# A change to a kernel

A Trainium2 kernel in raw Bass. Each change is traced through the code before it is run; then its result is given, and at the end why.

## The inputs

From the reference program:

~~~python
kernel_name = 'mk_perceiver_d1_seqx_r8_8704a6'
~~~

The reference program's inputs, by name, type and shape:

~~~text
x: float32 [1, 64, 256]
ctx_2048: float32 [1, 6272, 256]
L0_xattn_Wq: float32 [256, 256]
L0_xattn_Wk: float32 [256, 256]
L0_xattn_Wv: float32 [256, 256]
L0_attn_wq_codes: float32 [256, 2048]
L0_attn_wq_scales: float32 [8, 2048]
L0_attn_bq: float32 [2048]
L0_attn_wk_codes: float32 [256, 2048]
L0_attn_wk_scales: float32 [8, 2048]
L0_attn_bk: float32 [2048]
L0_attn_wv_codes: float32 [256, 2048]
L0_attn_wv_scales: float32 [8, 2048]
L0_attn_bv: float32 [2048]
L0_attn_wo_codes: float32 [2048, 256]
L0_attn_wo_scales: float32 [64, 256]
L0_attn_bo: float32 [256]
L0_ffn_gate_w: float32 [8, 256]
L0_ffn_gate_bias: float32 [8]
L0_ffn_shared_gw: float32 [704, 256]
L0_ffn_shared_dw: float32 [256, 352]
L0_ffn_up_w: float32 [8, 352, 256]
L0_ffn_down_w: float32 [8, 256, 176]
~~~

## The kernel

This version passes the check below. Parts that the changes do not touch are left out, as marked.

~~~python
from contextlib import ExitStack
import concourse.bass as bass
from concourse import mybir
F32 = mybir.dt.float32
F32R = mybir.dt.float32r
F16 = mybir.dt.float16
U32 = mybir.dt.uint32
ACT = mybir.ActivationFunctionType
ALU = mybir.AluOpType
AX_X = mybir.AxisListType.X
P = 128
N = 64
D = 256
DC = D // P
M = 6272
T = M // P
XH, XD = 32, 8
PAIRS = XH // 2
TERMS = 3
ROWS = TERMS * XD
RT = P // 2
PR = 2 * ROWS
KC = PAIRS * RT // P
VW = XD + 1
CT = 32
CG = P // CT
TRIO = 3
GROUPS = ((0, 0, TRIO), (TRIO * CG, TRIO, TRIO), (2 * TRIO * CG, 2 * TRIO, 2))
POS = XH // CG
HALF = N * XH // 2
SH, SD = 16, 128
HJ = SH // 2
HB = HJ // 2
FEAT = SH * SD
QB = 32
WS = 1024
RING = 2
NSL = DC * FEAT // WS
NB = D // QB
NQKV = 3 * NSL
UNITS = 4 * NSL
E, TOPK, H, HS = 8, 2, 176, 352
HC = H // 2
NR = E // 2 + 1
HID = NR * H
NK = -(-HID // P)
HR = HID - (NK - 1) * P
U = 8
PROJ, KV, TR, PV = 5, 4, 3, -1
FIRST, LAST = -(PROJ + 1), T - PV
HEAD = KV
LOOP0 = 1 - PV
ITERS = (T - PROJ - 1 - LOOP0) // U
LOOP1 = LOOP0 + ITERS * U
LAG = 7
LEAD, DEQ0, DEQ = 4, 0, 3
LN_EPS, RMS_EPS = 1e-5, 1e-6
class Tile:
    def __init__(self, i, c):
        self.i, self.c = i, c
    def ahead(self, k):
        return Tile(self.i, self.c + k)
    def exists(self):
        return self.i is not None or 0 <= self.c < T
    def slot(self, n):
        return self.c % n
    def count(self, per=1, plus=0):
        at = per * self.c + plus
        if self.i is None:
            return at if at > 0 else None
        return self.i * (U * per) + at
    def landed(self):
        n = (self.c // 4 + 1) * 16
        return n if self.i is None else self.i * (16 * U // 4) + n
def steps(engine, body, after):
    for c in range(FIRST, LOOP0):
        body(Tile(None, c))
        if c in after:
            after[c]()
    with engine.Fori(0, ITERS) as i:
        for j in range(U):
            body(Tile(i, LOOP0 + j))
    for c in range(LOOP1, LAST + 1):
        body(Tile(None, c))
def wait(engine, semaphore, count):
    if count is not None:
        engine.wait_ge(semaphore, count)
def perceiver(nc, x, ctx_t, xwq, xwkv, codes, scales, wo_scales, qkv_bias, bo, gate_w, gate_bias,
              up_w, down_w, eye, expert_ids, pair_heads, out):
    with ExitStack() as stack:
        def sb(name, shape, dt=F32):
            return stack.enter_context(nc.sbuf_tensor(name, shape, dt))
        def sem(name):
            return stack.enter_context(nc.semaphore(name))
        once = {}
        def ready(name):
            if name not in once:
                once[name] = sem(name)
            return once[name]
        ident = sb("ident", [P, P])
        ident16 = sb("ident16", [P, P], F16)
        iota = sb("iota", [P, E])
        eps_ln = sb("eps_ln", [P, 1])
        eps_rms = sb("eps_rms", [P, 1])
        twins = sb("twins", [P, DC, N])
        minus = sb("minus", [P, P])
        x_sb = sb("x_sb", [P, P])
        wq_sb = sb("wq_sb", [P, DC, D])
        wkv_f = sb("wkv_f", [P, DC, 2 * D])
        wkv_hi = sb("wkv_hi", [P, DC, 2 * D], F32R)
        wkv_lo = sb("wkv_lo", [P, DC, 2 * D], F32R)
        w_all = sb("w_all", [P, 4 * NSL, WS])
        s_ring = sb("s_ring", [P, RING, WS])
# ... lines 114 to 118 left out
        dn_sb = sb("dn_sb", [P, NK, 2, D])
        ctx_f = sb("ctx_f", [P, 4, DC, P])
        ctx_hi = sb("ctx_hi", [P, 2, DC, P], F32R)
        ctx_lo = sb("ctx_lo", [P, 2, DC, P], F32R)
        k_sq = sb("k_sq", [P, 2, D])
        k_ss = sb("k_ss", [P, 2, XH])
        k_ln = sb("k_ln", [P, 2, XH])
        k_r = sb("k_r", [P, 2, XH])
        k_n = sb("k_n", [P, 2, D])
        k12 = sb("k12", [P, 4, PAIRS, RT], F16)
        v_sb = sb("v_sb", [P, 8, XH, VW])
        kT = sb("kT", [P, 4, KC, P], F16)
        q_blk = sb("q_blk", [P, KC, 2, N], F16)
        blk_mask = sb("blk_mask", [P, 2])
        zeros = sb("zeros", [P, 512], F16)
        room = sb("room", [P, 4 * HALF])
        probs = room[:, 0:4 * HALF].rearrange("p (s h n) -> p s h n", s=2, h=2)
        hT = sb("hT", [P, DC, N])
        row_sum = sb("row_sum", [P, 1])
        spread = sb("spread", [P, P])
        bn = sb("bn", [P, 6])
        mv = sb("mv", [P, 2])
        mv_twin = sb("mv_twin", [P, 2])
        var = sb("var", [P, 4])
        rs = sb("rs", [P, 4])
        q_f = sb("q_f", [N, D])
        q_sq = sb("q_sq", [N, D])
        q_ss = sb("q_ss", [N, 3, XH])
        q_n = sb("q_n", [N, D])
        q_room = sb("q_room", [N, PAIRS, RT], F16)
        o_sb = sb("o_sb", [P, POS, N])
        o_den = sb("o_den", [P, XH // DC])
        o_cat = sb("o_cat", [P, XH // DC, XD])
        x1 = sb("x1", [P, P])
        x1b = sb("x1b", [P, P])
        x2 = sb("x2", [P, P])
        qk_sb = room[:, 0:FEAT].rearrange("p (w s n) -> p w s n", w=2, s=2)
        v_tok = room[:, FEAT:FEAT + 1024]
        pT = room[:, 3072:3584].rearrange("p (i m) -> p i m", m=P)
        s_p = room[:, 3584:4096].rearrange("p (i b k) -> p i b k", b=2, k=N)
        qkT = kT[:].rearrange("p s c m -> p (s c m)").bitcast(F32).rearrange(
            "p (w j b n) -> p w j b n", w=2, j=HJ, b=2)
# ... lines 161 to 174 left out
        g_we = sb("g_we", [P, E // 2])
        sig, act_g = (room[:, k * HID:(k + 1) * HID].rearrange("p (r n) -> p r n", n=H) for k in range(2))
        hid = room[:, 2 * HID:3 * HID]
        heT = room[:, 3 * HID:3 * HID + NK * P].rearrange("p (i m) -> p i m", m=P)
        ps = stack.enter_context(nc.psum_tensor("ps", [P, 8, 512], F32))
        ps_scores = [ps[:, 0:2, :], ps[:, 2:4, :]]
        ps_kv = [ps[:, 4, :], ps[:, 5, :]]
        ps_o = [ps[:, 6, 0:2 * TRIO * N], ps[:, 7, 0:2 * N]]
        ps_oT = ps[:, 0, 0:XH // DC * VW].rearrange("p (r v) -> p r v", v=VW)
# ... lines 184 to 193 left out
        ctx_hi_done, ctx_lo_done = sem("ctx_hi_done"), sem("ctx_lo_done")
        kv_mm, sq_done, ss_done = sem("kv_mm"), sem("sq_done"), sem("ss_done")
        ln_done, r_done, kn_done = sem("ln_done"), sem("r_done"), sem("kn_done")
        k1_done, k2_done, v_done = sem("k1_done"), sem("k2_done"), sem("v_done")
        keys_in = [sem(f"keys_in{k}") for k in range(4)]
        scores_mm, exp_done, pv_done = sem("scores_mm"), sem("exp_done"), sem("pv_done")
# ... lines 200 to 210 left out
        def key_parts(tile):
            return k12[:, tile.slot(4), :, 0:PR].rearrange("p r (h a d) -> p r h a d", h=2, a=TERMS)
        def key_part(tile, a):
            return key_parts(tile)[:, :, :, a, :]
        block = stack.enter_context(nc.Block())
        @block.sync
        def _(sp):
            sp.dma_start(x_sb[:], x).then_inc(ready("x_in"), 16)
            sp.dma_start(wkv_f[:, 1], xwkv[:, 1]).then_inc(ready("wkv_in1"), 16)
            def load(t):
                if t >= 4:
                    sp.wait_ge(ctx_hi_done, t - 3)
                    sp.wait_ge(ctx_lo_done, t - 3)
                sp.dma_start(ctx_f[:, t % 4], ctx_t[t]).then_inc(ctx_in[t % 4], 16)
            def turn(t):
                sp.wait_ge(k2_done, t + 1)
                if t >= 4:
                    sp.wait_ge(scores_mm, 2 * t - 6)
                rows = k12[:, t % 4].rearrange("p r w -> p (r w)")
                sp.dma_start_transpose(kT[:, t % 4], rows).then_inc(keys_in[t % 4], 16)
            def load_codes(u):
                sp.dma_start(w_all[:, u], codes[:, u]).then_inc(codes_in[u % RING], 16)
            def load_scales(u):
                sp.wait_ge(ring_free[u % RING], u // RING + 1)
                if u < NQKV:
                    sp.dma_start(s_ring[:, u % RING, 0:512], scales[u].unsqueeze(1).to_broadcast(
                        [NB, P // NB, 512])).then_inc(scales_in[u % RING], 16)
                else:
                    sp.dma_start(s_ring[:, u % RING], wo_scales[u - NQKV].unsqueeze(0).to_broadcast(
                        [QB, P // QB, WS])).then_inc(scales_in[u % RING], 16)
            def load_experts():
                for r in range(NR):
                    sp.dma_start(up_sb[:, :, r], up_w[:, :, r]).then_inc(ready("up_in"), 16)
                sp.dma_start(dn_sb[:], down_w).then_inc(ready("down_in"), 16)
# ... lines 245 to 249 left out
            for t in range(2, T + LAG):
                if t >= LAG:
                    turn(t - LAG)
                if t < T:
                    load(t)
                u, piece = divmod(t - LEAD, DEQ)
                if 0 <= u < UNITS and piece == 0:
                    load_codes(u)
                if 0 <= u < UNITS and piece == 1:
                    load_scales(u)
                if 2 <= t < 2 + len(small):
                    dst, src = small[t - 2]
                    sp.dma_start(dst, src).then_inc(ready("small_in"), 16)
# ... lines 263 to 267 left out
        def _(pool):
            pool.memset(zeros[:], 0.0).then_inc(ready("zeros"), 1)
            pool.memset(q_room[:, :, PR:RT], 0.0).then_inc(ready("pads"), 1)
            pool.memset(k12[:, :, :, PR:RT], 0.0).then_inc(ready("pads"), 1)
            pool.memset(v_sb[:, :, :, XD], 1.0).then_inc(ready("v_ones"), 1)
            for k in range(RING):
                pool.memset(s_ring[0:1, k, 0:1], 0.0).then_inc(ring_free[k], 1)
# ... lines 275 to 280 left out
            def dequantise(u):
                pool.wait_ge(codes_in[u % RING], (u // RING + 1) * 16)
                pool.wait_ge(scales_in[u % RING], (u // RING + 1) * 16)
                if u < NQKV:
                    w = w_all[:, u].rearrange("p (c n) -> p c n", c=DC)
                    s = s_ring[:, u % RING, 0:512].unsqueeze(1).to_broadcast([P, DC, 512])
                else:
                    w, s = w_all[:, u], s_ring[:, u % RING]
                nc.gpsimd.tensor_tensor(w, w, s, ALU.mult).then_inc(ring_free[u % RING], 1)
            def second_part(keys):
                wait(pool, k1_done, keys.count(plus=1))
                nc.gpsimd.tensor_tensor(
                    key_part(keys, 2),
                    k_n[:, keys.slot(2)].rearrange("p (r h d) -> p r h d", h=2, d=XD),
                    key_part(keys, 0), ALU.subtract).then_inc(k2_done, 1)
            for c in range(FIRST, LAST + 1):
                t = Tile(None, c)
                split, keys = t.ahead(PROJ + 1), t.ahead(TR)
                if keys.exists() and c < 0:
                    second_part(keys)
                if split.exists():
                    wait(pool, ctx_hi_done, split.count(plus=1))
                    nc.gpsimd.tensor_tensor(ctx_lo[:, split.slot(2)], ctx_f[:, split.slot(4)],
                                            ctx_hi[:, split.slot(2)].bitcast(F32),
                                            ALU.subtract).then_inc(ctx_lo_done, 1)
                if keys.exists() and c >= 0:
                    second_part(keys)
                u, piece = divmod(c - DEQ0, DEQ)
                if 0 <= u < UNITS and piece == 0:
                    dequantise(u)
        def layernorm_act(act, name):
            act.wait_ge(ready(name + "_var"), 5)
            nc.scalar.activation(rs[:, 0:1], var[:, 2:3], ACT.Ln, bias=eps_ln[:], scale=0.25).then_inc(
                ready(name + "_ln"), 1)
            act.wait_ge(ready(name + "_ln"), 1)
            nc.scalar.activation(rs[:, 1:2], rs[:, 0:1], ACT.Exp, scale=-0.5).then_inc(ready(name + "_r"), 1)
        @block.scalar
        def _(act):
            nc.scalar.preload_act_table_set("natural_log_exp_and_others")
            act.dma_start(ident[:], eye).then_inc(ready("eye_in"), 16)
            act.dma_start(wkv_f[:, 0], xwkv[:, 0]).then_inc(ready("wkv_in0"), 16)
            act.dma_start(ctx_f[:, 0], ctx_t[0]).then_inc(ctx_in[0], 16)
            def rounded_weights(c):
                act.wait_ge(ready(f"wkv_in{c}"), 16)
                nc.scalar.activation(wkv_hi[:, c], wkv_f[:, c], ACT.Copy).then_inc(ready(f"wkv_hi{c}"), 1)
            rounded_weights(0)
            act.wait_ge(ctx_in[0], 16)
            nc.scalar.activation(ctx_hi[:, 0], ctx_f[:, 0], ACT.Copy).then_inc(ctx_hi_done, 1)
            rounded_weights(1)
            act.wait_ge(ready("eps_set"), 2)
            layernorm_act(act, "ln1")
            def queries_copied():
                act.wait_ge(ready("q_mm"), 1)
                act.wait_ge(ready("ln1_scale"), 1)
                nc.scalar.activation(q_f[:], ps[0:N, 0, 0:D], ACT.Copy, scale=rs[0:N, 3:4]).then_inc(
                    ready("q_copied"), 1)
                act.wait_ge(ready("q_copied"), 1)
                nc.scalar.activation(q_sq[:], q_f[:], ACT.Square).then_inc(ready("q_sq"), 1)
            def queries_rms():
                act.wait_ge(ready("q_ss"), 1)
                nc.scalar.activation(q_ss[:, 1], q_ss[:, 0], ACT.Ln, bias=eps_rms[0:N],
                                     scale=1.0 / XD).then_inc(ready("q_ln"), 1)
                act.wait_ge(ready("q_ln"), 1)
                nc.scalar.activation(q_ss[:, 2], q_ss[:, 1], ACT.Exp, scale=-0.5).then_inc(ready("q_r"), 1)
            def exps(t, half):
                wait(act, scores_mm, t.count(2, half + 1))
                wait(act, pv_done, t.count(2, half - 3))
                nc.scalar.activation(probs[:, t.slot(2), half], ps_scores[half].rearrange("p b n -> p (b n)"),
                                     ACT.Exp).then_inc(exp_done, 1)
            def step(t):
                if t.exists():
                    exps(t, 0)
                r = t.ahead(KV)
                if r.exists():
                    a = r.slot(2)
                    wait(act, kv_mm, r.count(plus=1))
                    wait(act, ss_done, r.count(plus=-1))
                    nc.scalar.activation(k_sq[:, a], ps_kv[a][:, 0:D], ACT.Square).then_inc(sq_done, 1)
                if r.i is None and r.c == 1:
                    queries_rms()
                if r.i is None and 0 <= r.c < HEAD:
                    nc.scalar.activation(v_sb[:, r.slot(8), :, 0:XD], ps_kv[r.slot(2)][:, D:2 * D].rearrange("p (h d) -> p h d", d=XD),
                                         ACT.Copy).then_inc(v_done, 1)
                if t.exists():
                    exps(t, 1)
                if r.exists():
                    wait(act, ss_done, r.count(plus=1))
                    nc.scalar.activation(k_ln[:, a], k_ss[:, a], ACT.Ln, bias=eps_rms[:],
                                         scale=1.0 / XD).then_inc(ln_done, 1)
                    wait(act, ln_done, r.count(plus=1))
                    wait(act, kn_done, r.count(plus=-1))
                    nc.scalar.activation(k_r[:, a], k_ln[:, a], ACT.Exp, scale=-0.5).then_inc(r_done, 1)
            steps(act, step, {-4: queries_copied})
            act.wait_ge(pv_done, 2 * T)
            nc.scalar.activation(o_sb[:, 2 * TRIO:POS].rearrange("p a n -> p (a n)"), ps_o[1], ACT.Copy).then_inc(
                ready("o_pairs"), 1)
            layernorm_act(act, "ln2")
            act.wait_ge(ready("ln2_scale"), 1)
            for s in range(2):
                act.wait_ge(qk_mm, 2 * s + 1)
                nc.scalar.activation(qk_sb[:, 0, s], ps_qk[0][s], ACT.Copy, scale=rs[:, 3:4]).then_inc(q_out, 1)
                act.wait_ge(qk_mm, 2 * s + 2)
                nc.scalar.activation(qk_sb[:, 1, s], ps_qk[1][s], ACT.Copy, scale=rs[:, 3:4]).then_inc(k_out, 1)
            for s in range(2):
                pairs = slice(2 * s, 2 * s + 2)
                act.wait_ge(att_shifted, s + 1)
                nc.scalar.activation(s_p[:, pairs], s_p[:, pairs], ACT.Exp, scale=float(SD) ** -0.5).then_inc(att_exp, 1)
                act.wait_ge(v_mm, s + 1)
                nc.scalar.activation(v_tok[:, s * 512:(s + 1) * 512], ps_v[s], ACT.Copy, scale=rs[:, 3:4]).then_inc(
                    v_out, 1)
                act.wait_ge(pT_mm, s + 1)
# ... lines 392 to 395 left out
            act.wait_ge(ready("ln3_scale"), 1)
            nc.scalar.activation(g_sc[:], ps_gate, ACT.Sigmoid, scale=rs[:, 3:4]).then_inc(ready("gate_scores"), 1)
            def hidden_out(i):
                act.wait_ge(hT_mm, i + 1)
                rows = P if i < NK - 1 else HR
                nc.scalar.activation(heT[0:rows, i], ps_hT[i % 4][0:rows], ACT.Copy).then_inc(hT_out, 1)
            for r in range(NR):
                act.wait_ge(up_mm, r + 1)
                nc.scalar.activation(sig[:, r], ps[:, r, 0:H], ACT.Sigmoid, scale=rs[:, 3:4]).then_inc(sig_done, 1)
            for i in range(NK):
                hidden_out(i)
        def layernorm_dve(dve, name, src):
            nc.vector.tensor_reduce(row_sum[:], src, AX_X, ALU.add).then_inc(ready(name + "_sum"), 1)
            dve.wait_ge(ready(name + "_sum"), 1)
            dve.wait_ge(ready("twins"), 1)
            nc.vector.tensor_scalar(spread[:], twins[:].rearrange("p c n -> p (c n)"), row_sum[:], None,
                                    ALU.mult).then_inc(ready(name + "_spread"), 1)
            st = ready(name + "_stats")
# ... lines 414 to 422 left out
            dve.wait_ge(v, 2)
            nc.vector.tensor_scalar(var[:, 0:1], mv[:, 0:1], mv_twin[:, 0:1], None, ALU.subtract).then_inc(v, 1)
            nc.vector.tensor_scalar(var[:, 1:2], mv[:, 1:2], mv_twin[:, 1:2], 2.0, ALU.add, ALU.mult).then_inc(v, 1)
            dve.wait_ge(v, 4)
# ... lines 427 to 430 left out
        def newton_dve(dve, name):
            newton = ready(name + "_newton")
            dve.wait_ge(ready(name + "_var"), 6)
            dve.wait_ge(ready(name + "_r"), 1)
            nc.vector.tensor_scalar(rs[:, 2:3], var[:, 3:4], rs[:, 1:2], rs[:, 1:2], ALU.mult, ALU.mult).then_inc(
                newton, 1)
            dve.wait_ge(newton, 1)
            nc.vector.tensor_scalar(rs[:, 0:1], rs[:, 2:3], -0.5, 1.5, ALU.mult, ALU.add).then_inc(newton, 1)
            dve.wait_ge(newton, 2)
            nc.vector.tensor_scalar(rs[:, 3:4], rs[:, 0:1], rs[:, 1:2], None, ALU.mult).then_inc(
                ready(name + "_scale"), 1)
        @block.vector
        def _(dve):
            nc.vector.memset(eps_ln[:], LN_EPS).then_inc(ready("eps_set"), 1)
            nc.vector.memset(eps_rms[:], RMS_EPS).then_inc(ready("eps_set"), 1)
            dve.wait_ge(ready("x_in"), 16)
            layernorm_dve(dve, "ln1", x_sb[:])
            for c in range(DC):
                dve.wait_ge(ready(f"wkv_hi{c}"), 1)
                nc.vector.tensor_tensor(wkv_lo[:, c], wkv_f[:, c], wkv_hi[:, c].bitcast(F32), ALU.subtract).then_inc(
                    ready(f"wkv_lo{c}"), 1)
            newton_dve(dve, "ln1")
            qn = q_n[:].rearrange("p (h d) -> p h d", d=XD)
            qp = q_n[:].rearrange("p (r h d) -> p r h d", h=2, d=XD)
            def queries_squared():
                dve.wait_ge(ready("q_sq"), 1)
                nc.vector.tensor_reduce(q_ss[:, 0], q_sq[:].rearrange("p (h d) -> p h d", d=XD), AX_X,
                                        ALU.add).then_inc(ready("q_ss"), 1)
            def queries_split():
                dve.wait_ge(ready("q_r"), 1)
                nc.vector.scalar_tensor_tensor(
                    qn, q_f[:].rearrange("p (h d) -> p h d", d=XD), float(XD) ** -0.5,
                    q_ss[:, 2].unsqueeze(2).to_broadcast([N, XH, XD]), ALU.mult, ALU.mult).then_inc(
                    ready("q_n"), 1)
                dve.wait_ge(ready("q_n"), 1)
                for a in (0, 2):
                    nc.vector.tensor_copy(q_parts[:, :, :, a, :], qp).then_inc(ready("q_parts"), 1)
                dve.wait_ge(ready("q_parts"), 2)
                nc.vector.tensor_tensor(q_parts[:, :, :, 1, :], qp, q_parts[:, :, :, 0, :],
                                        ALU.subtract).then_inc(ready("q_parts"), 1)
            def queries_placed():
                dve.wait_ge(ready("qT_mm"), 1)
                dve.wait_ge(ready("mask_in"), 16)
                q_t = ps[:, 1, :].bitcast(F16)[:, 0:KC * N].rearrange("p (c n) -> p c n", c=KC)
                for s in range(2):
                    nc.vector.tensor_scalar(q_blk[:, :, s], q_t, blk_mask[:, s:s + 1], None,
                                            ALU.mult).then_inc(ready("q_blk"), 1)
            def split_context(t):
                split = t.ahead(PROJ + 1)
                if split.i is None and split.c == 0:
                    return
                if split.exists():
                    a = split.slot(4)
                    n = (split.c // 4 + 1) * 16
                    dve.wait_ge(ctx_in[a], n if split.i is None else split.i * (16 * U // 4) + n)
                    if split.i is None and split.c == 1:
                        dve.wait_ge(ctx_hi_done, 1)
                    wait(dve, kv_mm, split.count(plus=-1))
                    nc.vector.tensor_copy(ctx_hi[:, split.slot(2)], ctx_f[:, a]).then_inc(ctx_hi_done, 1)
            def keys_summed(r):
                wait(dve, sq_done, r.count(plus=1))
                wait(dve, ln_done, r.count(plus=-1))
                nc.vector.tensor_reduce(k_ss[:, r.slot(2)], k_sq[:, r.slot(2)].rearrange(
                    "p (h d) -> p h d", d=XD), AX_X, ALU.add).then_inc(ss_done, 1)
            def values_copied(r):
                wait(dve, kv_mm, r.count(plus=1))
                wait(dve, pv_done, r.count(2, -10))
                if r.i is None and r.c == HEAD:
                    dve.wait_ge(v_done, HEAD)
                nc.vector.tensor_copy(
                    v_sb[:, r.slot(8), :, 0:XD],
                    ps_kv[r.slot(2)][:, D:2 * D].rearrange("p (h d) -> p h d", d=XD)).then_inc(v_done, 1)
            def keys_scaled(r):
                kn = k_n[:, r.slot(2)].rearrange("p (h d) -> p h d", d=XD)
                wait(dve, r_done, r.count(plus=1))
                wait(dve, k2_done, r.count(plus=-1))
                nc.vector.tensor_tensor(
                    kn, ps_kv[r.slot(2)][:, 0:D].rearrange("p (h d) -> p h d", d=XD),
                    k_r[:, r.slot(2)].unsqueeze(2).to_broadcast([P, XH, XD]), ALU.mult).then_inc(kn_done, 1)
                wait(dve, kn_done, r.count(plus=1))
                back = r.ahead(-4)
                if back.exists():
                    dve.wait_ge(keys_in[back.slot(4)], back.landed())
                pairs = k_n[:, r.slot(2)].rearrange("p (r h d) -> p r h d", h=2, d=XD)
                nc.vector.tensor_copy(key_parts(r)[:, :, :, 0:2, :], pairs.unsqueeze(3).to_broadcast(
                    [P, PAIRS, 2, 2, XD])).then_inc(k1_done, 1)
            def step(t):
                r = t.ahead(KV)
                if r.i is None and r.c < HEAD:
                    if r.exists():
                        keys_summed(r)
                    split_context(t)
                    if r.c == 1:
                        queries_split()
                    if r.exists():
                        keys_scaled(r)
                else:
                    split_context(t)
                    if r.exists():
                        keys_summed(r)
                        values_copied(r)
                        keys_scaled(r)
            steps(dve, step, {-4: queries_squared, -3: queries_placed})
            dve.wait_ge(pv_done, 2 * T - 1)
            nc.vector.tensor_copy(o_sb[:, 0:2 * TRIO].rearrange("p a n -> p (a n)"), ps_o[0]).then_inc(
                ready("o_trios"), 1)
            dve.wait_ge(ready("oT_cross"), 1)
            nc.vector.reciprocal(o_den[:], ps_oT[:, :, XD]).then_inc(ready("o_den"), 1)
            dve.wait_ge(ready("o_den"), 1)
            nc.vector.tensor_tensor(o_cat[:], ps_oT[:, :, 0:XD],
                                    o_den[:].unsqueeze(2).to_broadcast([P, XH // DC, XD]), ALU.mult).then_inc(
                ready("o_cat"), 1)
            dve.wait_ge(ready("o_cat"), 1)
            nc.vector.tensor_tensor(x1[:], x_sb[:], o_cat[:].rearrange("p h d -> p (h d)"), ALU.add).then_inc(
                ready("x1"), 1)
            dve.wait_ge(ready("x1"), 1)
            layernorm_dve(dve, "ln2", x1[:])
            newton_dve(dve, "ln2")
            dve.wait_ge(ready("small_in"), 5 * 16)
            nc.vector.tensor_tensor(x1b[:], x1[:], bo_sb[:], ALU.add).then_inc(ready("x1b"), 1)
            def turned(w, s, turned_mm):
                dve.wait_ge(turned_mm, s + 1)
                heads = slice(s * HB, (s + 1) * HB)
                nc.vector.tensor_tensor(
                    qkT[:, w, heads], ps_qkT[w][s].rearrange("p (j b n) -> p j b n", j=HB, b=2),
                    bias_t[:, w].rearrange("p (b j) -> p j b", b=2)[:, heads].unsqueeze(3).to_broadcast([SD, HB, 2, N]),
                    ALU.add).then_inc(biased, 1)
            def shifted(s):
                sc = ps_s[s].rearrange("p (i b k) -> p i b k", i=2, b=2)
                pairs = slice(2 * s, 2 * s + 2)
                dve.wait_ge(att_mm, s + 1)
                nc.vector.tensor_reduce(s_max[:, pairs], sc, AX_X, ALU.max).then_inc(att_max, 1)
                dve.wait_ge(att_max, s + 1)
                nc.vector.tensor_tensor(s_p[:, pairs], sc, s_max[:, pairs].unsqueeze(3).to_broadcast([P, 2, 2, N]),
                                        ALU.subtract).then_inc(att_shifted, 1)
            def normalised(s):
                pairs = slice(2 * s, 2 * s + 2)
                dve.wait_ge(att_exp, s + 1)
                nc.vector.tensor_reduce(s_sum[:, pairs], s_p[:, pairs], AX_X, ALU.add).then_inc(att_sum, 1)
                dve.wait_ge(att_sum, s + 1)
                nc.vector.reciprocal(s_inv[:, pairs], s_sum[:, pairs]).then_inc(att_inv, 1)
                dve.wait_ge(att_inv, s + 1)
                nc.vector.tensor_tensor(s_p[:, pairs], s_p[:, pairs], s_inv[:, pairs].unsqueeze(3).to_broadcast(
                    [P, 2, 2, N]), ALU.mult).then_inc(att_p, 1)
            def values_out(s):
                heads = slice(s * HB, (s + 1) * HB)
                dve.wait_ge(oT_mm, s + 1)
                for b in range(2):
                    nc.vector.tensor_tensor(
                        oT[:, b, heads], ps_oTh[s][b],
                        bias_t[:, 2, b * HJ + s * HB:b * HJ + (s + 1) * HB].unsqueeze(2).to_broadcast([SD, HB, N]),
                        ALU.add).then_inc(oT_out, 1)
# ... lines 583 to 600 left out
            def link(i):
                route[0] += 1
                i.then_inc(r, 1)
                dve.wait_ge(r, route[0])
# ... lines 605 to 632 left out
        def _(pe):
            def turn_centred(name, src, given):
                pe.wait_ge(given, 1)
                nc.tensor.matmul(ps_turned, src, ident[:], start=True, stop=False)
                pe.wait_ge(ready(name + "_spread"), 1)
                pe.wait_ge(ready("minus"), 1)
                nc.tensor.matmul(ps_turned, minus[:], spread[:], start=False, stop=True).then_inc(
                    ready(name + "_hT_mm"), 1)
            def keep_busy(n):
                for _ in range(n):
                    nc.tensor.matmul(ps[:, 3, :], zeros[:, 0:P], zeros[:], start=True, stop=True, skip_group_check=True)
            def contract(dst, rhs, **flags):
                for c in range(DC):
                    last = nc.tensor.matmul(dst, hT[:, c, :], rhs(c), start=(c == 0), stop=(c == DC - 1))
                return last
            pe.wait_ge(ready("zeros"), 1)
            for sums in ps_o:
                nc.tensor.matmul(sums, zeros[:, 0:P], zeros[:, 0:sums.shape[1]], start=True, stop=True,
                                 skip_group_check=True)
            keep_busy(6)
# ... lines 653 to 655 left out
            def queries_mm():
                pe.wait_ge(ready("wq_in"), 16)
                pe.wait_ge(ready("ln1_hT"), 1)
                contract(ps[0:N, 0, 0:D], lambda c: wq_sb[:, c, :]).then_inc(ready("q_mm"), 1)
            def queries_turned():
                pe.wait_ge(ready("q_parts"), 3)
                pe.wait_ge(ready("ident16"), 1)
                pe.wait_ge(ready("pads"), 2)
                flat = q_room[:].rearrange("p r w -> p (r w)")
                for c in range(KC):
                    last = nc.tensor.transpose(ps[:, 1, :].bitcast(F16)[:, c * N:(c + 1) * N],
                                               flat[:, c * P:(c + 1) * P], ident16[0:N, 0:N])
                last.then_inc(ready("qT_mm"), 1)
            def scores(t, half):
                if half == 0:
                    if t.i is None and t.c == 0:
                        pe.wait_ge(ready("q_blk"), 2)
                        pe.wait_ge(ready("v_ones"), 1)
                    pe.wait_ge(keys_in[t.slot(4)], t.landed())
                wait(pe, exp_done, t.count(2, half - 1))
                for k in range(PAIRS // 2):
                    r = half * PAIRS // 2 + k
                    e, at = k % 2, k // 2 * P
                    rows = slice(e * RT, e * RT + PR)
                    last = nc.tensor.matmul(ps_scores[half][:, e, at:at + P], kT[rows, t.slot(4), r // 2],
                                            q_blk[rows, r // 2].rearrange("p h n -> p (h n)"), start=(k < 2),
                                            stop=(k >= PAIRS // 2 - 2), skip_group_check=True)
                last.then_inc(scores_mm, 1)
            def values(t, group):
                first, at, heads = GROUPS[group]
                if group < 2:
                    wait(pe, exp_done, t.count(2, group + 1))
                if group == 0:
                    wait(pe, v_done, t.count(plus=1))
                at = at % (2 * TRIO) * N
                moving = probs[:, t.slot(2)].rearrange("p h n -> p (h n)")
                for j in range(CG):
                    slot = first + heads * j
                    last = nc.tensor.matmul(ps_o[group // 2][CT * j:CT * j + heads * VW, at:at + heads * N],
                                            v_sb[:, t.slot(8), slot:slot + heads].rearrange("p h v -> p (h v)"),
                                            moving[:, slot * N:(slot + heads) * N], start=False, stop=False,
                                            skip_group_check=True)
                if group > 0:
                    last.then_inc(pv_done, 1)
            def step(t):
                pv, kv = t.ahead(PV), t.ahead(PROJ)
                for half in range(2):
                    if t.exists():
                        scores(t, half)
                for group in range(len(GROUPS)):
                    if pv.exists():
                        values(pv, group)
                if kv.exists():
                    wait(pe, ctx_hi_done, kv.count(plus=1))
                    wait(pe, v_done, kv.count(plus=-1))
                    wait(pe, kn_done, kv.count(plus=-1))
                    a = kv.slot(2)
                    for c in range(DC):
                        if kv.i is None and kv.c == 0:
                            pe.wait_ge(ready(f"wkv_hi{c}"), 1)
                        nc.tensor.matmul(ps_kv[a], ctx_hi[:, a, c], wkv_hi[:, c], start=(c == 0), stop=False)
                        if kv.i is None and kv.c == 0:
                            pe.wait_ge(ready(f"wkv_lo{c}"), 1)
                        nc.tensor.matmul(ps_kv[a], ctx_hi[:, a, c], wkv_lo[:, c], start=False, stop=False)
                    wait(pe, ctx_lo_done, kv.count(plus=1))
                    for c in range(DC):
                        last = nc.tensor.matmul(ps_kv[a], ctx_lo[:, a, c], wkv_hi[:, c], start=False, stop=(c == DC - 1))
                    last.then_inc(kv_mm, 1)
            steps(pe, step, {-5: queries_mm, -3: queries_turned})
            pe.wait_ge(ready("o_trios"), 1)
            pick = ident[:].rearrange("p (j v) -> p j v", v=CT)
            for at in range(POS):
                if at == 2 * TRIO:
                    pe.wait_ge(ready("o_pairs"), 1)
                own = at % TRIO * VW
                c, k = divmod(at, CG)
                last = nc.tensor.matmul(ps_oT[c * N:(c + 1) * N, k * CG:(k + 1) * CG], o_sb[:, at],
                                        pick[:, :, own:own + VW], start=True, stop=True, skip_group_check=True)
            last.then_inc(ready("oT_cross"), 1)
            keep_busy(7)
            turn_centred("ln2", x1[:], ready("x1"))
            pe.wait_ge(ready("ln2_hT"), 1)
            for k in range(RING):
                pe.wait_ge(ring_free[k], UNITS // RING + 1)
            def project(dst, w, s):
                for c in range(DC):
                    for b in range(2):
                        last = nc.tensor.matmul(dst[b * N:(b + 1) * N], hT[:, c, :],
                                                w_all[:, 3 * (2 * b + s) + w, c * 512:(c + 1) * 512],
                                                start=(c == 0), stop=(c == DC - 1), skip_group_check=True)
                return last
            def turn_heads(w, s, copied, done):
                pe.wait_ge(copied, s + 1)
                for j in range(HB):
                    last = nc.tensor.transpose(ps_qkT[w][s][:, j * P:(j + 1) * P],
                                               qk_sb[:, w, s, j * SD:(j + 1) * SD], ident[:])
                last.then_inc(done, 1)
            def attend(s):
                pe.wait_ge(biased, 2 * s + 2)
                for j in range(s * HB, (s + 1) * HB):
                    a, i = j % 2, j // 2 % 2
                    for b in range(2):
                        at = (2 * i + b) * N
                        last = nc.tensor.matmul(ps_s[s][a * N:(a + 1) * N, at:at + N], qkT[:, 0, j, b],
                                                qkT[:, 1, j, b], start=True, stop=True, skip_group_check=True)
                last.then_inc(att_mm, 1)
            def turn_probs(s):
                pe.wait_ge(att_p, s + 1)
                for i in range(2):
                    last = nc.tensor.transpose(ps_pT[s][:, i * P:(i + 1) * P],
                                               s_p[:, 2 * s + i].rearrange("p b k -> p (b k)"), ident[:])
                last.then_inc(pT_mm, 1)
            def weigh(s):
                pe.wait_ge(v_out, s + 1)
                pe.wait_ge(pT_out, s + 1)
                for j in range(s * HB, (s + 1) * HB):
                    a, i = j % 2, j // 2
                    for b in range(2):
                        last = nc.tensor.matmul(ps_oTh[s][b][:, j % HB], v_tok[b * N:(b + 1) * N, j * SD:(j + 1) * SD],
                                                pT[b * N:(b + 1) * N, i, a * N:(a + 1) * N], start=True, stop=True,
                                                skip_group_check=True)
                last.then_inc(oT_mm, 1)
            wo = w_all[:, NQKV:].rearrange("p s (h n) -> p (s h) n", n=D)
            def join_heads(s):
                pe.wait_ge(oT_out, 2 * s + 2)
                for j in range(s * HB, (s + 1) * HB):
                    for b in range(2):
                        for c in range(DC):
                            last = nc.tensor.matmul(ps_wo[c * N:(c + 1) * N], oT[:, b, j],
                                                    wo[:, b * HJ + j, c * P:(c + 1) * P], start=(j == 0 and b == 0),
                                                    stop=(j == HJ - 1 and b == 1), skip_group_check=True)
                return last
# ... lines 788 to 810 left out
            for a in range(2):
                for c in range(DC):
                    last = nc.tensor.matmul(ps_gate[a * N:(a + 1) * N], hT[:, c, :], gate_sb[:, c, :],
                                            start=(c == 0), stop=(c == DC - 1), skip_group_check=True)
            last.then_inc(ready("gate_mm"), 1)
            pe.wait_ge(ready("up_in"), NR * 16)
            def go_up(r):
                for c in range(DC):
                    for a in range(2):
                        last = nc.tensor.matmul(ps[a * N:(a + 1) * N, r, 0:2 * H], hT[:, c, :], up_sb[:, c, r, a],
                                                start=(c == 0), stop=(c == DC - 1), skip_group_check=True)
                last.then_inc(up_mm, 1)
            def turn_hidden(i):
                cols = hid[:, i * P:min(HID, (i + 1) * P)]
                pe.wait_ge(hid_done, (min(HID, (i + 1) * P) - 1) // H + 1)
                if i >= 4:
                    pe.wait_ge(hT_out, i - 3)
                nc.tensor.transpose(ps_hT[i % 4][0:cols.shape[1]], cols, ident[:]).then_inc(hT_mm, 1)
            def go_down(i):
                rows = P if i < NK - 1 else HR
                pe.wait_ge(hT_out, i + 1)
                for a in range(2):
                    for c in range(DC):
                        last = nc.tensor.matmul(ps_down[c * N:(c + 1) * N], heT[0:rows, i, a * N:(a + 1) * N],
                                                dn_sb[0:rows, i, a, c * P:(c + 1) * P], start=(i == 0 and a == 0),
                                                stop=(i == NK - 1 and a == 1), skip_group_check=True)
                return last
# ... lines 838 to 848 left out
def kernel(x, ctx_2048, L0_xattn_Wq, L0_xattn_Wk, L0_xattn_Wv, L0_attn_wq_codes, L0_attn_wq_scales,
# ... lines 850 to 856 left out
    def rows(w):
        w = np.asarray(w)
        return w.reshape(NB, DC, P // NB, w.shape[1]).transpose(0, 2, 1, 3).reshape(P, DC, w.shape[1])
    def halves(a):
        a = np.asarray(a)
        return a.reshape(-1, NB, DC, P // NB).transpose(0, 2, 1, 3).reshape(a.shape)
# ... lines 863 to 871 left out
    def v_cols(w):
        w = np.asarray(w)
        return w.reshape(-1, SH, P // QB, QB).transpose(0, 1, 3, 2).reshape(w.shape)
# ... lines 875 to 891 left out
    arrays = {
# ... lines 893 to 908 left out
        "expert_ids": np.tile(np.arange(E, dtype=np.float32), (P, 1)),
# ... lines 910 to 913 left out
    args = [nc.dram_tensor(n, a.shape, mybir.dt.from_np(a.dtype), kind="ExternalInput").ap()
            for n, a in arrays.items()]
    out = nc.dram_tensor("out", (P, P), F32, kind="ExternalOutput").ap()
# ... lines 917 to 921 left out
~~~

## The check

Each version is built for the chip and then run in the instruction-level simulator with its race detector on. The run must end, and the outputs must be finite and agree with the reference within bounds. A version can fail by a data race, a semaphore race, a deadlock, NaN or inf, wrong values, a read of memory that it has not written, or a refusal by the build. The simulator fills memory that was never written with NaN and refuses most reads of bytes that still belong to an earlier tile. The race detector takes semaphore waits and drains, with what follows from them, as order. Queue order serves between TensorE's matmuls and transposes, except in the row-tile case below; on another engine it does not order a compute instruction's write after an earlier compute instruction's read, whatever the distance. It also counts as data races, when nothing orders them, two engines on one PSUM bank and 32-partition quadrant, reads included; two matmuls from different row tiles of one tiling mode into one bank and quadrant; and two Pool instructions in which different Q7 cores both read or both write the same 16 partitions, the cores being counted from each operand's start partition. A wait on an engine's compute instruction covers its earlier compute instructions. Most reads of SBUF or PSUM bytes last written under another tensor's name are refused, padding included.

## Change 1, to the kernel above

~~~diff
--- before.py
+++ after.py
@@ -46,11 +46,11 @@
 NK = -(-HID // P)
 HR = HID - (NK - 1) * P
 U = 8
-PROJ, KV, TR, PV = 5, 4, 3, -1
-FIRST, LAST = -(PROJ + 1), T - PV
-HEAD = KV
-LOOP0 = 1 - PV
-ITERS = (T - PROJ - 1 - LOOP0) // U
+PROJ, KV, TR, PV = 5, 5, 4, -1
+FIRST, LAST = -(PROJ + 2), T - PV
+HEAD = 4
+LOOP0 = 4
+ITERS = (T - PROJ - 2 - LOOP0) // U
 LOOP1 = LOOP0 + ITERS * U
 LAG = 7
 LEAD, DEQ0, DEQ = 4, 0, 3
@@ -64,6 +64,10 @@
         return self.i is not None or 0 <= self.c < T
     def slot(self, n):
         return self.c % n
+    def odd(self):
+        return self.c % 2 == 1
+    def probs_slot(self):
+        return 0 if self.odd() else 1 + self.c // 2 % 2
     def count(self, per=1, plus=0):
         at = per * self.c + plus
         if self.i is None:
@@ -131,8 +135,8 @@
         q_blk = sb("q_blk", [P, KC, 2, N], F16)
         blk_mask = sb("blk_mask", [P, 2])
         zeros = sb("zeros", [P, 512], F16)
-        room = sb("room", [P, 4 * HALF])
-        probs = room[:, 0:4 * HALF].rearrange("p (s h n) -> p s h n", s=2, h=2)
+        room = sb("room", [P, 6 * HALF])
+        probs = room[:].rearrange("p (s h n) -> p s h n", s=3, h=2)
         hT = sb("hT", [P, DC, N])
         row_sum = sb("row_sum", [P, 1])
         spread = sb("spread", [P, P])
@@ -295,17 +299,17 @@
                     key_part(keys, 0), ALU.subtract).then_inc(k2_done, 1)
             for c in range(FIRST, LAST + 1):
                 t = Tile(None, c)
-                split, keys = t.ahead(PROJ + 1), t.ahead(TR)
-                if keys.exists() and c < 0:
+                split, keys = t.ahead(PROJ + 2), t.ahead(TR)
+                if keys.exists() and c < -1:
                     second_part(keys)
                 if split.exists():
                     wait(pool, ctx_hi_done, split.count(plus=1))
                     nc.gpsimd.tensor_tensor(ctx_lo[:, split.slot(2)], ctx_f[:, split.slot(4)],
                                             ctx_hi[:, split.slot(2)].bitcast(F32),
                                             ALU.subtract).then_inc(ctx_lo_done, 1)
-                if keys.exists() and c >= 0:
+                if keys.exists() and c >= -1:
                     second_part(keys)
-                u, piece = divmod(c - DEQ0, DEQ)
+                u, piece = divmod(c + 1 - DEQ0, DEQ)
                 if 0 <= u < UNITS and piece == 0:
                     dequantise(u)
         def layernorm_act(act, name):
@@ -344,33 +348,38 @@
                 nc.scalar.activation(q_ss[:, 2], q_ss[:, 1], ACT.Exp, scale=-0.5).then_inc(ready("q_r"), 1)
             def exps(t, half):
                 wait(act, scores_mm, t.count(2, half + 1))
-                wait(act, pv_done, t.count(2, half - 3))
-                nc.scalar.activation(probs[:, t.slot(2), half], ps_scores[half].rearrange("p b n -> p (b n)"),
+                wait(act, pv_done, t.count(2, half - 3 if t.odd() else half - 7))
+                nc.scalar.activation(probs[:, t.probs_slot(), half], ps_scores[half].rearrange("p b n -> p (b n)"),
                                      ACT.Exp).then_inc(exp_done, 1)
-            def step(t):
-                if t.exists():
-                    exps(t, 0)
-                r = t.ahead(KV)
-                if r.exists():
-                    a = r.slot(2)
-                    wait(act, kv_mm, r.count(plus=1))
-                    wait(act, ss_done, r.count(plus=-1))
-                    nc.scalar.activation(k_sq[:, a], ps_kv[a][:, 0:D], ACT.Square).then_inc(sq_done, 1)
+            def keys_squared(r):
+                wait(act, kv_mm, r.count(plus=1))
+                wait(act, ss_done, r.count(plus=-1))
+                nc.scalar.activation(k_sq[:, r.slot(2)], ps_kv[r.slot(2)][:, 0:D], ACT.Square).then_inc(sq_done, 1)
                 if r.i is None and r.c == 1:
                     queries_rms()
-                if r.i is None and 0 <= r.c < HEAD:
+                if r.i is None and r.c < HEAD:
                     nc.scalar.activation(v_sb[:, r.slot(8), :, 0:XD], ps_kv[r.slot(2)][:, D:2 * D].rearrange("p (h d) -> p h d", d=XD),
                                          ACT.Copy).then_inc(v_done, 1)
-                if t.exists():
-                    exps(t, 1)
+            def keys_rms(r):
+                a = r.slot(2)
+                wait(act, ss_done, r.count(plus=1))
+                nc.scalar.activation(k_ln[:, a], k_ss[:, a], ACT.Ln, bias=eps_rms[:],
+                                     scale=1.0 / XD).then_inc(ln_done, 1)
+                wait(act, ln_done, r.count(plus=1))
+                wait(act, kn_done, r.count(plus=-1))
+                nc.scalar.activation(k_r[:, a], k_ln[:, a], ACT.Exp, scale=-0.5).then_inc(r_done, 1)
+            def step(t):
+                r = t.ahead(KV)
+                if r.exists() and not t.odd():
+                    keys_squared(r)
+                for half in range(2):
+                    if t.exists():
+                        exps(t, half)
+                if r.exists() and t.odd():
+                    keys_squared(r)
                 if r.exists():
-                    wait(act, ss_done, r.count(plus=1))
-                    nc.scalar.activation(k_ln[:, a], k_ss[:, a], ACT.Ln, bias=eps_rms[:],
-                                         scale=1.0 / XD).then_inc(ln_done, 1)
-                    wait(act, ln_done, r.count(plus=1))
-                    wait(act, kn_done, r.count(plus=-1))
-                    nc.scalar.activation(k_r[:, a], k_ln[:, a], ACT.Exp, scale=-0.5).then_inc(r_done, 1)
-            steps(act, step, {-4: queries_copied})
+                    keys_rms(r)
+            steps(act, step, {-5: queries_copied})
             act.wait_ge(pv_done, 2 * T)
             nc.scalar.activation(o_sb[:, 2 * TRIO:POS].rearrange("p a n -> p (a n)"), ps_o[1], ACT.Copy).then_inc(
                 ready("o_pairs"), 1)
@@ -476,7 +485,7 @@
                     nc.vector.tensor_scalar(q_blk[:, :, s], q_t, blk_mask[:, s:s + 1], None,
                                             ALU.mult).then_inc(ready("q_blk"), 1)
             def split_context(t):
-                split = t.ahead(PROJ + 1)
+                split = t.ahead(PROJ + 2)
                 if split.i is None and split.c == 0:
                     return
                 if split.exists():
@@ -494,7 +503,7 @@
                     "p (h d) -> p h d", d=XD), AX_X, ALU.add).then_inc(ss_done, 1)
             def values_copied(r):
                 wait(dve, kv_mm, r.count(plus=1))
-                wait(dve, pv_done, r.count(2, -10))
+                wait(dve, pv_done, r.count(2, -14))
                 if r.i is None and r.c == HEAD:
                     dve.wait_ge(v_done, HEAD)
                 nc.vector.tensor_copy(
@@ -530,7 +539,7 @@
                         keys_summed(r)
                         values_copied(r)
                         keys_scaled(r)
-            steps(dve, step, {-4: queries_squared, -3: queries_placed})
+            steps(dve, step, {-5: queries_squared, -4: queries_placed})
             dve.wait_ge(pv_done, 2 * T - 1)
             nc.vector.tensor_copy(o_sb[:, 0:2 * TRIO].rearrange("p a n -> p (a n)"), ps_o[0]).then_inc(
                 ready("o_trios"), 1)
@@ -688,7 +697,7 @@
                 if group == 0:
                     wait(pe, v_done, t.count(plus=1))
                 at = at % (2 * TRIO) * N
-                moving = probs[:, t.slot(2)].rearrange("p h n -> p (h n)")
+                moving = probs[:, t.probs_slot()].rearrange("p h n -> p (h n)")
                 for j in range(CG):
                     slot = first + heads * j
                     last = nc.tensor.matmul(ps_o[group // 2][CT * j:CT * j + heads * VW, at:at + heads * N],
@@ -697,31 +706,41 @@
                                             skip_group_check=True)
                 if group > 0:
                     last.then_inc(pv_done, 1)
+            def project_context(kv):
+                wait(pe, ctx_hi_done, kv.count(plus=1))
+                wait(pe, v_done, kv.count(plus=-1))
+                wait(pe, kn_done, kv.count(plus=-1))
+                a = kv.slot(2)
+                for c in range(DC):
+                    if kv.i is None and kv.c == 0:
+                        pe.wait_ge(ready(f"wkv_hi{c}"), 1)
+                    nc.tensor.matmul(ps_kv[a], ctx_hi[:, a, c], wkv_hi[:, c], start=(c == 0), stop=False)
+                    if kv.i is None and kv.c == 0:
+                        pe.wait_ge(ready(f"wkv_lo{c}"), 1)
+                    nc.tensor.matmul(ps_kv[a], ctx_hi[:, a, c], wkv_lo[:, c], start=False, stop=False)
+                wait(pe, ctx_lo_done, kv.count(plus=1))
+                for c in range(DC):
+                    last = nc.tensor.matmul(ps_kv[a], ctx_lo[:, a, c], wkv_hi[:, c], start=False, stop=(c == DC - 1))
+                last.then_inc(kv_mm, 1)
             def step(t):
-                pv, kv = t.ahead(PV), t.ahead(PROJ)
-                for half in range(2):
-                    if t.exists():
+                if t.exists():
+                    for half in range(2):
                         scores(t, half)
-                for group in range(len(GROUPS)):
-                    if pv.exists():
-                        values(pv, group)
-                if kv.exists():
-                    wait(pe, ctx_hi_done, kv.count(plus=1))
-                    wait(pe, v_done, kv.count(plus=-1))
-                    wait(pe, kn_done, kv.count(plus=-1))
-                    a = kv.slot(2)
-                    for c in range(DC):
-                        if kv.i is None and kv.c == 0:
-                            pe.wait_ge(ready(f"wkv_hi{c}"), 1)
-                        nc.tensor.matmul(ps_kv[a], ctx_hi[:, a, c], wkv_hi[:, c], start=(c == 0), stop=False)
-                        if kv.i is None and kv.c == 0:
-                            pe.wait_ge(ready(f"wkv_lo{c}"), 1)
-                        nc.tensor.matmul(ps_kv[a], ctx_hi[:, a, c], wkv_lo[:, c], start=False, stop=False)
-                    wait(pe, ctx_lo_done, kv.count(plus=1))
-                    for c in range(DC):
-                        last = nc.tensor.matmul(ps_kv[a], ctx_lo[:, a, c], wkv_hi[:, c], start=False, stop=(c == DC - 1))
-                    last.then_inc(kv_mm, 1)
+                if t.i is None and t.c <= 0:
+                    if t.ahead(PROJ).exists():
+                        project_context(t.ahead(PROJ))
+                elif t.odd():
+                    for kv in (t.ahead(PROJ), t.ahead(PROJ + 1)):
+                        if kv.exists():
+                            project_context(kv)
+                else:
+                    for pv in (t.ahead(PV - 1), t.ahead(PV)):
+                        if pv.exists():
+                            for group in range(len(GROUPS)):
+                                values(pv, group)
             steps(pe, step, {-5: queries_mm, -3: queries_turned})
+            for group in range(len(GROUPS)):
+                values(Tile(None, T - 1), group)
             pe.wait_ge(ready("o_trios"), 1)
             pick = ident[:].rearrange("p (j v) -> p j v", v=CT)
             for at in range(POS):
~~~

### Trace

1. The hunks, in order.
 - Constants: KV 5, TR 4, FIRST -7, HEAD 4, LOOP0 4, ITERS (49-7-4)//8 = 4, LOOP1 36. PV stays -1, so LAST = 49+1 = 50.
 - `Tile` gains `odd` and `probs_slot`.
 - `room` grows to 6*HALF floats, and `probs` has 3 slots.
 - Pool: split at t+7, `second_part` on t+4, order switch at -1, dequantise one step earlier.
 - ACT: new `pv_done` counts, parity-dependent order of `keys_squared` and `exps`, queries hook at -5.
 - DVE: split at t+7, `pv_done` count -14, hooks at -5 and -4.
 - PE: `project_context` in pairs on odd steps, `values` in pairs on even steps, plus one trailing `values(Tile(None, T - 1), group)` after `steps`. These touch `ps_kv` (banks 4, 5) and `ps_o` (banks 6, 7).

2. Loop bounds. Static steps run -7..3, the hardware loop covers 4..35, and the static tail is 36..50. Inside the loop, `exists()` is always true. The furthest look-ahead is 35+7 = 42 < 49 and the furthest look-back is 4-2 = 2. U = 8 keeps every modulus (2, 4, 8, and the period 4 of `c // 2 % 2`) stable across trips.

3. Probs slots. Odd tiles use slot 0, reused after 2. Even tiles use 1 + c//2%2, reused after 4. A finished tile k means pv_done = 2(k+1). Odd t=5: the waits are 7 and 8, and tile 3 complete is 8; half 0 (heads 0..15) is read by groups 0 and 1, so 7 suffices. Even t=4: the waits are 1 and 2, and tile 0 complete is 2. For t=0..2 the counts are not positive and nothing was there before. Both reuses are ordered.

4. Coverage of projections. t=-5..0 gives kv 0..5. t=1 gives 6, 7; t=3 gives 8, 9; t=43 gives 48 (49 does not exist). Each tile is projected once. `project_context(t+6)` at odd t waits for kn_done and v_done of tile t+4, which DVE makes in step t-1, and for the split of t+6, also from DVE step t-1. The bank reuse is covered, as `kn_done` follows `r_done`, which follows the ACT square.

5. Does ACT's parity order make a cycle? Even t: `keys_squared(t+5)` comes first and needs kv_mm t+6. That tile was projected in PE step t-1. For t=0, tile 5 is projected in PE step 0 after scores(0), which wait on no exp. Odd t: `exps(t)` need scores(t), which need only exps(t-1), and values(t-2), issued at PE step t-1. At even t, PE `values(t-1)` needs exps(t-1), the first work of ACT step t-1. No cycle.

6. Head. DVE -7 returns for tile 0, and -6 splits tile 1. DVE -5 handles r=0, then splits tile 2 after kv_mm 1, from PE step -5. ACT -5 finishes r=0 and then runs `queries_copied`; PE `queries_mm` follows step -5, and DVE `queries_squared` follows -5. At -4, ACT's `queries_rms` inside `keys_squared(1)` feeds DVE's `queries_split`. After -4, DVE waits for `qT_mm`, which PE gives after project(2) at -3. That needs split 2 (DVE -5), `ctx_lo` 2 (Pool -5) and kn_done 1. It closes. At -1, DVE takes r=4 with split first, and Pool also takes the split first at -1. Here `v_done` waits for HEAD = 4, the four ACT copies.

7. Pool, SP and v_sb. `second_part(t+4)` needs k1 of t+4, from DVE step t-1. DVE `keys_scaled(t+5)` needs k2 of tile t+3, from Pool step t-1, and the transpose of t+1, which waits for scores of t-3. For dequantise u at step 3u-1, scales are issued in SP turn 3u+5, which needs Pool step 3u-6 and ring_free from dequantise(u-2). `values_copied` waits for 2r-14 = 2(r-7), exactly tile r-8 done, the former owner of the 8-deep slot. For r=t+5 that is tile t-3, done by PE step t-1. Closed.

8. Space. The printed tensors, with `up_sb` taken from its use as 28160 bytes, sum to: 90408 through `s_ring`; 118568 with `up_sb`; 132904 with `dn_sb`; 141096 with the context tiles; 171560 through `kT`; 174640 through `zeros`; 199216 with `room` at 24576; 205820 through `q_room`; 209980 through `x2`. The Trainium skill's SBUF page gives about 208 KiB usable, about 212800 bytes, so about 2800 bytes remain. The declarations at lines 161 to 174 (`oT`, gate tiles) are left out, so the total cannot be formed. The later aliases of `room` reach 4096 floats at most, inside the tensor.

9. Coverage of `values`. The even branch is:
 `for pv in (t.ahead(PV - 1), t.ahead(PV))`.
 t=2 gives 0, 1; t=4 gives 2, 3; t=34 gives 32, 33; t=36 gives 34, 35; t=48 gives 46, 47. Is t=50 executed? `for c in range(LOOP1, LAST + 1)` is range(36, 51), so yes. There, scores are skipped and 50 is positive and even, so pv is 48 and 49. 48 exists (0 <= 48 < 49) and 49 does not. So `values(48, group)` runs for all three groups at step 50. After `steps` the added lines run `values(Tile(None, T - 1), group)` for tile 48 again. Tile 48 is accumulated twice with start=False, and pv_done climbs to 98 and then to 100.

10. What the second pass meets. In the first, group 1 brings pv_done to 97 and group 2 to 98. DVE has `dve.wait_ge(pv_done, 2 * T - 1)`, which is 97, then copies `ps_o[0]` (bank 6). The repeated groups 0 and 1 write the same columns of bank 6, with waits only on `exp_done` 97 and 98 and `v_done` 49, all long met. PE's first wait on the copy, `pe.wait_ge(ready("o_trios"), 1)`, comes after them. Nothing orders the DVE read with these matmuls.

11. ACT does likewise: `act.wait_ge(pv_done, 2 * T)` is 98, then it reads `ps_o[1]` (bank 7). The repeated group 2 writes bank 7 with no wait on ACT. The PSUM page of the Trainium skill makes a TensorE write beside a VectorE or ScalarE access of the same bank and quadrant a collision, and the check counts this too. The missing edge holds on every schedule, since the wait counts name only the first pass.

12. Even without the detector, tile 48 would weigh double in numerator and denominator to the extent that the copies see it, which would give slightly wrong values. That shows only at the output comparison. `pv_done` increments all come from PE in order, so no semaphore race stands out.

13. Weighing. The pipeline, slots and head close. The certain fault is the doubled tail tile: step 50 already does tile 48, and the trailing call writes `ps_o` after the counts that release both readers. The forecast is a data race on PSUM banks 6 and 7 between PE and DVE or ACT, ahead of wrong values. A smaller risk is the unseen SBUF remainder.

Verdict before the run: it fails with a data race (chance of passing: 3 in 100).

### Result

The version failed with a data race.

~~~text
PsumBankConflict: PSUM bank conflict (core 0): DVE READ(ps) and the earlier PE WRITE(ps) both use PSUM bank 6, partitions 0-31, and nothing orders them: the earlier instruction is PE instruction #1691 and engine DVE is only synchronized with PE instructions through #1682.
Prior Instruction I-2982 :  PE Matmult wait:S[exp_done]>=98 out=[dt.float32@ps_set+3264:[[4096, 27], [1, 192]]] in=[dt.float32@room_set+2816:[[6144, 128], [1, 192]], dt.float32@v_sb_set+108:[[2304, 128], [1, 27]]] start_tensor_calc=False stop_tensor_calc=False tile_size=(128, 32) tile_position=(0, 0) 
Current Instruction I-1613 : DVE TensorCopy wait:S[pv_done]>=97 out=[dt.float32@o_sb_set:[[512, 128], [1, 384]]] in=[dt.float32@ps_set+3072:[[4096, 128], [1, 384]]]  update:S[o_trios]++1
~~~

## Trying a fix

Steps 9 and 10 found it. PE #1691, waiting for `exp_done` 98 and writing at 3264 in bank 6, is the trailing call's repeated group 1; DVE's wait for `pv_done` 97 reaches only #1682, step 50's group 1. Removing the duplicate also cures bank 7.

~~~diff
--- before.py
+++ after.py
@@ -740,6 +740,4 @@
                                 values(pv, group)
             steps(pe, step, {-5: queries_mm, -3: queries_turned})
-            for group in range(len(GROUPS)):
-                values(Tile(None, T - 1), group)
             pe.wait_ge(ready("o_trios"), 1)
             pick = ident[:].rearrange("p (j v) -> p j v", v=CT)
~~~

Step 50 alone then accumulates tile 48, so `pv_done` ends at 98 and the waits for 97 and 98 again follow the last writes to banks 6 and 7. Every tile from 0 to 48 is accumulated once. The later aliases of `room` are written after PE's reads of `probs`, through `oT_cross`. The patch adds no wait and no space. The remaining risk is a second fault in the tail or in left-out lines that the stop concealed. Chance of passing: 90 in 100.

The patched version passed the check.

The run confirms that the duplicate was the only fault that this check found: with it gone, the readers of both banks pass, and no second fault came to light. It was not run on a chip. The patch cures the fault by removing the late writes; it adds no wait and gives up none of the paired steps or three probs slots. Another place to mend was `LAST`: with the steps ending at `T`, the trailing call alone would do tile 48. That was not run.

## Why change 1 failed

By the check's rule, two engines on one PSUM bank and 32-partition quadrant need an order. Before the change, each tile passed through `values` once, so the counts 97 and 98 marked the last writes to the two banks.

The output can be wrong on a chip too. The PSUM page gives a collision error and bad data if accesses overlap; otherwise tile 48 counts twice in whatever a copy reads after the second pass.

The trace in hindsight. The forecast was right, and steps 9 and 10 decided it. Step 5 has a false phrase: scores "need only exps(t-1)". They also wait for the transposed keys, `pe.wait_ge(keys_in[t.slot(4)], t.landed())`. That edge closes too, since the keys are made steps ahead. The step's exception for t=0 is also needed at t=-4 and t=-2, where tile t+5 is projected in PE step t and not t-1; no scores come before it there. Step 6 misplaces one call: in DVE step -5 `split_context(t)` runs between `keys_summed(r)` and `keys_scaled(r)`, not after all of r=0, which leaves its conclusion unchanged.

Step 8 rested partly on left-out declarations; the version reached the simulator, so space sufficed. The pass of the patched version settles the pipeline, slot and head doubts of steps 3 to 7 as far as the check reaches. The second race of step 11, ACT on bank 7, was never reported by itself, and the patched version has neither it nor step 12's double weight.

To carry over. When a change regroups the tiles of a software-pipelined loop or adds a call after it, run the last steps by hand to see whether each tile is done exactly once. Then compare the final semaphore total with the counts that release the readers: a write to their bank and quadrant that comes after those counts needs an order of its own.
